# A change to a kernel

A Trainium2 kernel in Tile for eight cores. Each change is traced through the code before it is run; then its result is given, and at the end why.

## The inputs

From the reference program:

~~~python
kernel_name = 'mk_recurrent_d1_jaxref_r4_39b83b'
_drawn_inputs = setup_float32
def setup_float32(seed: int=0):
    np.random.seed(seed)
    _w = jnp.asarray
    def _L0_attn_setup():
        import jax, jax.numpy as jnp
        import numpy as np
        import math
        DIM = 256
        HEADS = 16
        HEAD_DIM = DIM // HEADS
        B, N = (1, 1024)
        key = jax.random.key(0)
        k1, k2, k3, k4 = jax.random.split(key, 4)
        content = jax.random.normal(k1, (B, N, DIM), dtype=jnp.float32)
        Wq = jnp.eye(DIM, dtype=jnp.float32) + 0.02 * jax.random.normal(k2, (DIM, DIM), dtype=jnp.float32)
        Wk = jnp.eye(DIM, dtype=jnp.float32) + 0.02 * jax.random.normal(k3, (DIM, DIM), dtype=jnp.float32)
        Wv = jnp.eye(DIM, dtype=jnp.float32) + 0.02 * jax.random.normal(k4, (DIM, DIM), dtype=jnp.float32)
        return {'content': content, 'Wq': Wq, 'Wk': Wk, 'Wv': Wv}
    _L0_attn_in = _L0_attn_setup()
    def _L0_ffn_setup():
        import jax, jax.numpy as jnp
        import numpy as np
        BLOCK = 16
        _GRID = jnp.array([0.0, 0.5, 1.0, 1.5, 2.0, 3.0, 4.0, 6.0], dtype=jnp.float32)
        _MID = jnp.array([0.25, 0.75, 1.25, 1.75, 2.5, 3.5, 5.0], dtype=jnp.float32)
        def fp4_quant_dequant(x):
            shape = x.shape
            xb = x.reshape(shape[:-1] + (shape[-1] // BLOCK, BLOCK))
            scale = jnp.max(jnp.abs(xb), axis=-1, keepdims=True) / 6.0
            scale = jnp.maximum(scale, jnp.float32(1e-12))
            xn = xb / scale
            idx = jnp.searchsorted(_MID, jnp.abs(xn))
            q = _GRID[idx] * jnp.sign(xn) * scale
            return q.reshape(shape)
        def fp4_linear(x, w):
            xq = fp4_quant_dequant(x)
            wq = fp4_quant_dequant(w)
            return jnp.einsum('bsk,nk->bsn', xq, wq)
        key = jax.random.key(0)
        k1, k2, k3, k4 = jax.random.split(key, 4)
        H, I = (256, 704)
        x = jax.random.normal(k1, (4, 1024, H), dtype=jnp.float32)
        w_gate = jax.random.normal(k2, (I, H), dtype=jnp.float32) * 0.02
        w_up = jax.random.normal(k3, (I, H), dtype=jnp.float32) * 0.02
        w_down = jax.random.normal(k4, (H, I), dtype=jnp.float32) * 0.02
        return {'x': x, 'w_gate': w_gate, 'w_up': w_up, 'w_down': w_down}
    _L0_ffn_in = _L0_ffn_setup()
    _d = {'L0_attn_content': _L0_attn_in['content'], 'L0_attn_Wq': _L0_attn_in['Wq'], 'L0_attn_Wk': _L0_attn_in['Wk'], 'L0_attn_Wv': _L0_attn_in['Wv'], 'L0_ffn_w_gate': _L0_ffn_in['w_gate'], 'L0_ffn_w_up': _L0_ffn_in['w_up'], 'L0_ffn_w_down': _L0_ffn_in['w_down']}
    _x0 = _d['L0_attn_content']
    _d['L0_attn_content'] = jax.random.normal(jax.random.fold_in(jax.random.key(0), 1), (4, 2048, 256), dtype=_x0.dtype)
    del _x0
    return _d
def setup_float32(seed=0):
    import zlib
    import numpy as np
    out = dict(_drawn_inputs(seed))
    spreads = {}
    factors = {'L0_attn_Wq': 8.0,
     'L0_attn_Wk': 8.0,
     'L0_attn_Wv': 8.0,
     'L0_ffn_w_gate': 8.0,
     'L0_ffn_w_up': 8.0,
     'L0_ffn_w_down': 8.0}
    for name, (base, spread) in spreads.items():
        noise = np.random.default_rng([zlib.crc32(name.encode()), seed]).standard_normal(out[name].shape)
        drawn = base * np.exp(spread * noise) if base else spread * noise
        out[name] = jnp.asarray(drawn.astype(out[name].dtype))
    for name, factor in factors.items():
        out[name] = (out[name] * factor).astype(out[name].dtype)
    return out
def setup_inputs():
    return {k: jnp.asarray(v).astype(jnp.bfloat16) for k, v in setup_float32(0).items()}
~~~

## The kernel

This version passes the check below. Parts that the changes do not touch are left out, as marked.

~~~python
from concourse import mybir
import concourse.bass as bass
dt = mybir.dt
A = mybir.AluOpType
AF = mybir.ActivationFunctionType
AX = mybir.AxisListType
EN = mybir.EngineType
BF, F16, F32, U32 = dt.bfloat16, dt.float16, dt.float32, dt.uint32
ALL = [list(range(8))]
SHIFT = 60.0
AUX = 16.0
WS = 64.0
def input_shard_spec():
    return {
        "L0_attn_content": (("core_a", "core_b"), None, None),
        "L0_attn_Wq": (None, "hbm"),
        "L0_attn_Wk": (None, "hbm"),
        "L0_attn_Wv": (None, "hbm"),
        "L0_ffn_w_gate": ("hbm", None),
        "L0_ffn_w_up": ("hbm", None),
        "L0_ffn_w_down": (None, "hbm"),
    }
def kernel(tc, ins, outs):
# ... lines 24 to 26 left out
    V, S, T, G = nc.vector, nc.scalar, nc.tensor, nc.gpsimd
    xd = x[0, :, :].rearrange("(t p) f -> p t f", p=128)
    RW = (128, 128, 96)
    with (
        tc.sbuf_pool(name="const", bufs=1) as cp,
        tc.sbuf_pool(name="work", bufs=2) as wp,
        tc.sbuf_pool(name="quant", bufs=4) as qp,
        tc.sbuf_pool(name="pp", bufs=4) as ppool,
        tc.sbuf_pool(name="mdp", bufs=10) as mdp,
        tc.psum_pool(name="ps", bufs=2) as ps,
        tc.psum_pool(name="pm", bufs=1) as pm,
    ):
        xs = cp.tile([128, 16, 256], BF, name="xs")
        for c in range(4):
            (nc.sync, nc.scalar)[c % 2].dma_start(out=xs[:, 4 * c : 4 * c + 4, :], in_=xd[:, 4 * c : 4 * c + 4, :])
        wraw = cp.tile([128, 2, 3, 128], BF, name="wraw")
        for i, n in enumerate(("L0_attn_Wk", "L0_attn_Wq", "L0_attn_Wv")):
            G.dma_start(out=wraw[:, :, i, :], in_=ins[n][:, :].rearrange("(k p) c -> p k c", p=128))
        wgr = cp.tile([128, 2, 3, 256], BF, name="wgr")
# ... lines 46 to 50 left out
        wdr = cp.tile([128, 2, 352], BF, name="wdr")
        nc.sync.dma_start(out=wdr[:, 0, :], in_=ins["L0_ffn_w_down"][bass.ds(j * 128, 128), :])
        nc.sync.dma_start(out=wdr[:, 1, :], in_=ins["L0_ffn_w_down"][bass.ds(128 - j * 128, 128), :])
        xres = cp.tile([128, 16, 128], BF, name="xres")
# ... lines 55 to 57 left out
        id16 = cp.tile([128, 128], F16, name="id16")
        idbf = cp.tile([128, 128], BF, name="idbf")
        idf = cp.tile([128, 128], F32, name="idf")
        tri = cp.tile([128, 128], BF, name="tri")
        eps = cp.tile([128, 1], F32, name="eps")
        wpad = cp.tile([128, 2, 2, 2, 4, 32], F16, name="wpad")
        wkv = cp.tile([128, 2, 2, 128], F16, name="wkv")
        va = cp.tile([128, 16, 8, 17], BF, name="va")
        mp = [cp.tile([128, 4, 4, 32], F16, name=f"mp{i}") for i in range(2)]
        ksp = cp.tile([128, 2, 4, 32], F16, name="ksp")
        blk = cp.tile([128, 4], BF, name="blk")
        hq = [cp.tile([128, 384], BF, name=f"hq{i}") for i in range(2)]
        kb = cp.tile([128, 1], F32, name="kb")
        V.memset(eps[:], 1e-5)
        G.memset(idf[:], 1.0)
        G.affine_select(out=idf[:], in_=idf[:], pattern=[[-1, 128]], base=0, channel_multiplier=1,
                        compare_op=A.is_equal, fill=0.0)
        V.memset(wpad[:], 0.0)
        idv = idf[:].rearrange("p (h r) -> p h r", h=4)
        dume = cp.tile([128, 1], F32, name="dume")
        xn = cp.tile([128, 16, 256], F16, name="xn", tag="E0")
        xnT = cp.tile([128, 2, 2048], F16, name="xnT", tag="E1")
        KT = cp.tile([128, 2, 2048], F16, name="KT")
        QT = cp.tile([128, 2, 2048], F16, name="QT")
        ktok = cp.tile([128, 16, 128], F16, name="ktok")
        k2 = cp.tile([128, 16, 64], F32, name="k2", tag="E2")
        st = cp.tile([128, 16, 6], F32, name="st")
        mv = cp.tile([128, 16, 2], F32, name="mv")
        sd = cp.tile([128, 16], F32, name="sd")
        rstd = cp.tile([128, 16], F32, name="rstd")
        nmr = cp.tile([128, 16], F32, name="nmr")
        nk = cp.tile([128, 16, 8], F32, name="nk")
        nmx = cp.tile([128, 4], F32, name="nmx")
        nb = cp.tile([128, 4, 4], F32, name="nb")
        kbst = cp.tile([128, 4, 4, 16], F16, name="kbst")
        ksT = cp.tile([128, 2, 128], F16, name="ksT")
        s16 = cp.tile([128, 16, 8, 16], BF, name="s16")
        gg = cp.tile([128, 16, 128], BF, name="gg")
        def stats(c):
            for t in range(4 * c, 4 * c + 4):
                V.bn_stats(out=st[:, t, :], in_=xs[:, t, :])
            for t in range(4 * c, 4 * c + 4):
                V.bn_aggr(out=mv[:, t, :], in_=st[:, t, :])
        def sqrt(c):
            cs = slice(4 * c, 4 * c + 4)
            S.activation(sd[:, cs], mv[:, cs, 1], AF.Sqrt, bias=eps[:], scale=1.0)
        def norm(c):
            cs = slice(4 * c, 4 * c + 4)
            V.reciprocal(rstd[:, cs], sd[:, cs])
            V.scalar_tensor_tensor(out=nmr[:, cs], in0=mv[:, cs, 0], scalar=-1.0, in1=rstd[:, cs], op0=A.mult, op1=A.mult)
            for u in range(4):
                t = 4 * c + u
                (V if u < 2 else G).tensor_scalar(out=xn[:, t, :], in0=xs[:, t, :], scalar1=rstd[:, t : t + 1],
                                                  scalar2=nmr[:, t : t + 1], op0=A.mult, op1=A.add)
        hp = {}
        def trans(c):
            p = hp["t", c] = pm.tile([128, 2, 512], F16, name="pt", tag=("mi", "acc")[c % 2])
            for u in range(4):
                for k in range(2):
                    T.transpose(p[:, k, 128 * u : 128 * u + 128], xn[:, 4 * c + u, 128 * k : 128 * k + 128], id16[:])
        def evac_x(c):
            S.copy(xnT[:, :, 512 * c : 512 * c + 512], hp["t", c][:])
        def proj_T(o, i, g, c):
            for k in range(2):
                T.matmul(o, lhsT=wpad[:, k, i, g, :, :].rearrange("p h r -> p (h r)"),
                         rhs=xnT[:, k, 512 * c : 512 * c + 512], start=(k == 0), stop=(k == 1))
        def proj_tok(o, i, c):
            for u in range(4):
                for k in range(2):
                    T.matmul(o[:, 128 * u : 128 * u + 128], lhsT=xnT[:, k, 512 * c + 128 * u : 512 * c + 128 * u + 128],
                             rhs=wkv[:, k, i, :], start=(k == 0), stop=(k == 1))
        def evac_K(o, g, c):
            S.activation(KT[:, g, 512 * c : 512 * c + 512], o, AF.Identity, bias=kb[:], scale=1.0)
        def evac_V(o, c):
            S.copy(va[:, 4 * c : 4 * c + 4, :, 0:16], o.rearrange("p (t h d) -> p t h d", t=4, d=16))
        def ktok_pe(c):
            p = hp["k", c] = ps.tile([128, 3, 512], F32, name="pj", tag="sc")
            proj_tok(p[:, 1, :], 0, c)
        def ktok_out(c):
            p = hp["k", c][:, 1, :].rearrange("p (t f) -> p t f", t=4)
            S.activation(k2[:, 4 * c : 4 * c + 4, :], p[:, :, 0:64], AF.Square)
            S.copy(ktok[:, 4 * c : 4 * c + 4, :], p)
        def KT_pe(c):
            proj_T(hp["k", c][:, 0, :], 0, 0, c)
        def KT_out(c):
            evac_K(hp["k", c][:, 0, :], 0, c)
        def sel_norm(g, c):
            V.tensor_reduce(out=nk[:, 4 * c : 4 * c + 4, 4 * g : 4 * g + 4],
                            in_=k2[:, 4 * c : 4 * c + 4, :].rearrange("p t (h d) -> p t h d", d=16), op=A.add, axis=AX.X)
        def pick(n_out, k_out, n_in, k_in):
            o1 = wp.tile([128, 4, 4], F16, name="oh", tag="oh")
            k1 = wp.tile([128, 4, 4, 16], F16, name="kso", tag="kso")
            V.tensor_reduce(out=n_out, in_=n_in.rearrange("p t h -> p h t"), op=A.max, axis=AX.X)
            V.tensor_tensor(out=o1[:], in0=n_in, in1=n_out.unsqueeze(1).to_broadcast([128, 4, 4]), op=A.is_ge)
            V.tensor_tensor(out=k1[:], in0=k_in, in1=o1[:].unsqueeze(3).to_broadcast([128, 4, 4, 16]), op=A.mult)
            with nc.allow_low_precision(reason="one key per row is selected: a sum of one non-zero term"):
                V.tensor_reduce(out=k_out, in_=k1[:].rearrange("p t h d -> p h d t"), op=A.add, axis=AX.X)
        def sel_pick(g, c):
            ts = slice(4 * c, 4 * c + 4)
            pick(nb[:, c, :], kbst[:, c, :, :], nk[:, ts, 4 * g : 4 * g + 4],
                 ktok[:, ts, 64 * g : 64 * g + 64].rearrange("p t (h d) -> p t h d", d=16))
        def sel_final(g):
            pick(nmx[:], ksp[:, g, :, 0:16], nb[:], kbst[:])
        def sel_T(g, p):
            T.transpose(p, ksp[:, g, :, :].rearrange("p h r -> p (h r)"), id16[:])
        units = [(0, 0), (0, 1), (0, 2), (1, 0), (1, 1), (1, 2), (0, 3), (1, 3)]
        class StandIn:
            def __init__(self, n):
                self.n, (self.g, self.qt) = n, units[n]
                self.mx = wp.tile([128, 4, 4], F32, name="mx", tag="mx")
                self.m2 = wp.tile([128, 4, 4], F32, name="m2", tag="m2")
                self.sel = wp.tile([128, 4, 4], F32, name="sel", tag="sel")
                self.pr = wp.tile([128, 512], BF, name="pr", tag="pr")
                self.cs = slice(512 * self.qt, 512 * self.qt + 512)
            def prod(self):
                V.tensor_tensor(out=self.pr[:], in0=QT[:, self.g, self.cs], in1=KT[:, self.g, self.cs], op=A.mult)
            def self_pe(self, p):
                for q0 in range(4):
                    T.matmul(p[:, q0, :], lhsT=self.pr[:, 128 * q0 : 128 * q0 + 128], rhs=blk[:], start=True, stop=True)
            def self_out(self, p):
                V.tensor_copy(self.sel[:], p.rearrange("p q h -> p h q"))
            def s1_pe(self, p, h):
                for q0 in range(4):
                    b = 512 * self.qt + 128 * q0
                    T.matmul(p[:, q0, :], lhsT=QT[32 * h : 32 * h + 32, self.g, b : b + 128],
                             rhs=ksT[32 * h : 32 * h + 32, self.g, :], start=True, stop=True, tile_position=(32 * h, 0))
            def s1_max(self, p, h):
                V.tensor_reduce(out=self.mx[:, h, :], in_=p, op=A.max, axis=AX.X)
            def small(self):
                m = mp[self.n % 2]
                V.tensor_tensor(out=self.mx[:], in0=self.mx[:], in1=self.sel[:], op=A.max)
                V.tensor_scalar(out=self.mx[:], in0=self.mx[:], scalar1=-1.0 / AUX, scalar2=-SHIFT / AUX, op0=A.mult, op1=A.add)
                V.tensor_copy(m[:, :, :, 16], self.mx[:].rearrange("p h q -> p q h"))
                V.tensor_tensor(out=m[:, :, :, 17], in0=self.mx[:].rearrange("p h q -> p q h"), in1=m[:, :, :, 16], op=A.subtract)
            def mp_T(self, p):
                for q0 in range(4):
                    T.transpose(p[:, 128 * q0 : 128 * q0 + 128], mp[self.n % 2][:, q0, :, :].rearrange("p h r -> p (h r)"), id16[:])
            def add(self, p):
                o = QT[:, self.g, self.cs]
                V.tensor_tensor(out=o, in0=p, in1=o, op=A.add)
        si = StandIn(0)
        def head():
            wr = lambda i, g: wraw[:, :, i, 64 * g : 64 * g + 64].rearrange("p k (h d) -> p k h d", d=16)
            def wcopy(g):
                for k in range(2):
                    S.copy(wpad[:, k, 0, g, :, 0:16], wr(0, g)[:, k])
                    S.activation(wpad[:, k, 1, g, :, 0:16], wr(1, g)[:, k], AF.Copy, scale=0.25)
# ... lines 205 to 214 left out
            trans(1)
            evac_x(0)
            ktok_pe(0)
            sqrt(2)
# ... lines 219 to 224 left out
            ktok_pe(1)
            trans(2)
            norm(3)
            KT_pe(0)
            V.tensor_reduce(out=kb[:], in_=idv[:, :, 16:20], op=A.add, axis=AX.XY)
            V.tensor_scalar(out=kb[:], in0=kb[:], scalar1=AUX, scalar2=None, op0=A.mult)
            ktok_out(1)
            evac_x(2)
            KT_out(0)
            p = hp["k", 0][:, 2, :]
            proj_T(p, 1, 0, 0)
            trans(3)
            S.activation(dume[:], eps[:], AF.Exp)
            KT_pe(1)
            ktok_pe(2)
            S.copy(QT[:, 0, 0:512], p)
            evac_x(3)
            ktok_out(2)
            KT_out(1)
            ktok_pe(3)
            KT_pe(2)
            for c in range(2):
                sel_norm(0, c)
                sel_pick(0, c)
            G.memset(ksp[:], 0.0)
            for m in mp:
                G.memset(m[:], 0.0)
            blkf = cp.tile([128, 4], F32, name="blkf")
            V.tensor_reduce(out=blkf[:], in_=idv[:, :, 0:16], op=A.add, axis=AX.X)
            V.tensor_copy(blk[:], blkf[:])
            si.prod()
            ktok_out(3)
            KT_out(2)
            KT_pe(3)
            for c in range(2, 4):
                sel_norm(0, c)
                sel_pick(0, c)
            sel_final(0)
            KT_out(3)
            G.memset(va[:, :, :, 16:17], 1.0)
            S.copy(wkv[:, :, 1, :], wraw[:, :, 2, :])
            psf = pm.tile([128, 4, 4], F32, name="psf", tag="acc")
            si.self_pe(psf[:])
            si.self_out(psf[:])
            p = ps.tile([128, 3, 512], F32, name="pj", tag="sc")
            proj_T(p[:, 1, :], 1, 0, 1)
            S.copy(QT[:, 0, 512:1024], p[:, 1, :])
            proj_tok(p[:, 0, :], 1, 0)
            evac_V(p[:, 0, :], 0)
            proj_tok(p[:, 2, :], 1, 1)
            evac_V(p[:, 2, :], 1)
            pk = pm.tile([128, 128], F16, name="pks", tag="mi")
            sel_T(0, pk[:])
            V.tensor_copy(ksT[:, 0, :], pk[:])
            for h in range(4):
                p1 = pm.tile([128, 4, 128], F32, name="s1", tag=("acc", "mi")[h % 2])
                si.s1_pe(p1[:], h)
                si.s1_max(p1[:], h)
            p = ps.tile([128, 3, 512], F32, name="pj", tag="sc")
            proj_tok(p[:, 1, :], 1, 2)
            evac_V(p[:, 1, :], 2)
            proj_tok(p[:, 2, :], 1, 3)
            evac_V(p[:, 2, :], 3)
            wcopy(1)
            si.small()
            pq = pm.tile([128, 512], F16, name="pmT", tag="mi")
            si.mp_T(pq[:])
            si.add(pq[:])
            G.tensor_copy(idbf[:], idf[:])
# ... lines 294 to 298 left out
        wgT = cp.tile([128, 2, 2, 352], F16, name="wgT")
        wdT = cp.tile([128, 3, 256], BF, name="wdT")
        xqT = cp.tile([128, 2, 2048], F16, name="xqT")
        def quant(dst, src, P, nb, post, pool, v=None):
            s3 = src.rearrange("p (b e) -> p b e", e=16)
            am = qp.tile([128, nb], F32, name="am", tag="am")
            sc = qp.tile([128, nb], F32, name="qsc", tag="sc")
            iv = qp.tile([128, nb], F32, name="qiv", tag="iv")
            if v is None:
                v = qp.tile([128, nb, 16], F32, name="qv", tag="qv")
            m = qp.tile([128, nb, 16], F32, name="qm", tag="qm")
            n = nb * 16
            bc = lambda a: a[0:P, :].unsqueeze(2).to_broadcast([P, nb, 16])
            V.tensor_reduce(out=am[0:P, :], in_=s3, op=A.max, axis=AX.X, apply_absolute_value=True)
            V.tensor_scalar(out=sc[0:P, :], in0=am[0:P, :], scalar1=1.0 / 6.0, scalar2=1e-12, op0=A.mult, op1=A.max)
            V.tensor_scalar(out=am[0:P, :], in0=sc[0:P, :], scalar1=1.0 + 2.0**-22, scalar2=None, op0=A.mult)
            V.reciprocal(iv[0:P, :], am[0:P, :])
            V.tensor_scalar(out=sc[0:P, :], in0=sc[0:P, :], scalar1=-post, scalar2=None, op0=A.mult)
            if pool:
                G.tensor_tensor(out=v[0:P], in0=s3, in1=bc(iv), op=A.mult)
                yield "D", 1.2 * n + 400, 2
            else:
                yield "D", 1.2 * n + 400, 0
                V.tensor_tensor(out=v[0:P], in0=s3, in1=bc(iv), op=A.mult)
                yield "D", 1.1 * n + 60, 0
            V.tensor_scalar(out=m[0:P].bitcast(U32), in0=v[0:P].bitcast(U32), scalar1=0x7F800000, scalar2=0x00400000,
                            op0=A.bitwise_and, op1=A.bitwise_or)
            V.tensor_scalar(out=m[0:P], in0=m[0:P], scalar1=1.5, scalar2=2.0**22, op0=A.max, op1=A.mult)
            yield "D", 1.1 * n + 120, 0
            V.tensor_tensor(out=v[0:P], in0=v[0:P], in1=m[0:P], op=A.add)
            V.tensor_tensor(out=m[0:P], in0=m[0:P], in1=v[0:P], op=A.subtract)
            yield "D", 2.2 * n + 120, 0
            if pool:
                G.tensor_tensor(out=dst.rearrange("p (b e) -> p b e", e=16), in0=m[0:P], in1=bc(sc), op=A.mult)
                yield "D", 0, 2
            else:
                V.tensor_tensor(out=dst.rearrange("p (b e) -> p b e", e=16), in0=m[0:P], in1=bc(sc), op=A.mult)
                yield "D", 1.1 * n + 60, 1
        def mi(shape, dtype, name):
            return pm.tile(shape, dtype, name=name, tag="mi")
        lock = set()
        done = set()
        seen = set()
        def g_gate_up(i):
            wq = cp.tile([128, 3, 256], F16, name="wq", tag=f"wq{i}")
            yield from quant(wq[:, 0:2, :].rearrange("p a b -> p (a b)"),
                             wgr[:, i, 0:2, :].rearrange("p a b -> p (a b)"), 128, 32, WS, i == 1)
            yield from quant(wq[0:96, 2, :], wgr[0:96, i, 2, :], 96, 16, WS, i == 1)
            yield "P", 700, 1
            p = mi([128, 2, 352], F16, "pw")
            for k in range(2):
                for r in range(3):
                    T.transpose(p[:, k, 128 * r : 128 * r + RW[r]], wq[0 : RW[r], r, 128 * k : 128 * k + 128],
                                id16[0 : RW[r], 0 : RW[r]])
            yield "E", 800, 1
            V.tensor_copy(wgT[:, :, i, :], p[:])
            done.add(f"w{i}")
        def g_down():
            wq2 = cp.tile([128, 2, 352], BF, name="wq2", tag="wq0")
            yield from quant(wq2[:].rearrange("p a b -> p (a b)"), wdr[:].rearrange("p a b -> p (a b)"), 128, 44, 1.0, True)
            yield "P", 700, 1
            p = mi([128, 3, 256], BF, "pw2")
            for r in range(3):
                for k in range(2):
                    T.transpose(p[0 : RW[r], r, 128 * k : 128 * k + 128], wq2[:, k, 128 * r : 128 * r + RW[r]], idbf[:])
            yield "E", 900, 1
            V.tensor_copy(wdT[:, 0:2, :], p[:, 0:2, :])
            V.tensor_copy(wdT[0:96, 2, :], p[0:96, 2, :])
            done.add("w2")
        def g_xq(c):
            xq = wp.tile([128, 4, 256], F16, name="xq", tag="xq")
            for u in range(2):
                x32 = qp.tile([128, 32, 16], F32, name="x32", tag="qv")
# ... lines 372 to 387 left out
        def g_tok(t):
# ... lines 389 to 395 left out
            th = qp.tile([128, 22, 16], F32, name="th", tag="qv")
            th_ = th[:].rearrange("p a b -> p (a b)")
            yield "A", 0, 1
            S.activation(th_, p[:], AF.Tanh, scale=0.5 / WS)
            yield "E", 450, 1
            V.scalar_tensor_tensor(out=th_, in0=th_, scalar=1.0, in1=p[:], op0=A.add, op1=A.mult)
            yield "P", 590, 0
            p = mi([128, 352], F32, "pu")
            for k in range(2):
                T.matmul(p[:], lhsT=xqT[:, k, 128 * t : 128 * t + 128], rhs=wgT[:, k, 1, :], start=(k == 0), stop=(k == 1))
            yield "E", 450, 1
            V.scalar_tensor_tensor(out=th_, in0=th_, scalar=0.5 / (WS * WS), in1=p[:], op0=A.mult, op1=A.mult)
            yield from quant(hq[t % 2][:, 0:352], th_, 128, 22, 1.0, True, th)
            yield "P", 330, 1
            p = mi([128, 3, 128], BF, "ph")
            for r in range(3):
                T.transpose(p[:, r, :], hq[t % 2][:, 128 * r : 128 * r + 128], idbf[:])
            yield "E", 470, 1
            hT = wp.tile([128, 3, 128], BF, name="hT", tag="hT")
            V.tensor_copy(hT[:], p[:])
            yield "P", 640, 2
            p = mi([128, 256], F32, "py")
            for r in range(3):
                T.matmul(p[:], lhsT=hT[0 : RW[r], r, :], rhs=wdT[0 : RW[r], r, :], start=(r == 0), stop=(r == 2))
            if c not in yo:
                yo[c] = wp.tile([128, 4, 128], F32, name="yo", tag="yo")
                yp[c] = wp.tile([128, 4, 128], BF, name="yp", tag="yp")
# ... lines 423 to 426 left out
        def g_y(c):
# ... lines 428 to 432 left out
            ye = cp.tile([128, 8, 512], BF, name="ye", tag=f"E{c % 2}")
# ... lines 434 to 440 left out
            ys = wp.tile([128, 512], F32, name="ys", tag="ys")
            V.tensor_tensor(out=ys[:], in0=ye[:, bass.ds(partner, 1), :].rearrange("p a f -> p (a f)"),
                            in1=yo[c][:].rearrange("p t c -> p (t c)"), op=A.add)
            yield "A", 0, 1
            ty = wp.tile([128, 512], F32, name="ty", tag="ty")
            S.activation(ty[:], ys[:], AF.Tanh, scale=0.5)
            yield "D", 600, 1
# ... lines 448 to 451 left out
        def g_proj():
            def one(i, g, c):
                p = mi([128, 512], F32, "pj2")
                proj_T(p[:], i, g, c)
                return p
            for c in range(2, 4):
                if c == 3:
                    yield "P", 870, 0
                p = one(1, 0, c)
                yield "E", 600, 1
                V.tensor_copy(QT[:, 0, 512 * c : 512 * c + 512], p[:])
                done.add(f"q{c}")
# ... lines 464 to 514 left out
        pieces = [[0, 3], [1, 4], [2, 5], [6], [7]]
        unit_done = set()
        def g_emit(ps_):
            g0, qt = units[ps_[0]]
            W = 64 * len(ps_)
            sl = slice(4 * qt, 4 * qt + 4)
            cs = slice(64 * g0, 64 * g0 + W)
            o = cp.tile([128, 4, W], BF, name="o16", tag=f"o{ps_[0]}")
            e = cp.tile([128, 8, 4, W], BF, name="ev", tag=f"ev{ps_[0]}")
            V.tensor_tensor(out=o[:], in0=s16[:, sl, :, :].rearrange("p q h d -> p q (h d)")[:, :, cs], in1=gg[:, sl, cs], op=A.mult)
            V.scalar_tensor_tensor(out=o[:], in0=o[:], scalar=0.5, in1=xres[:, sl, cs], op0=A.mult, op1=A.add)
            e2 = e[:].rearrange("p r q c -> p r (q c)")
            yield "D", 600, 0
            while lock:
                yield "D", 0, 1
            lock.add(1)
            with tc.collective(replica_groups=ALL, shared_outs=[e2], sems=1) as cc:
                inc = cc.remote_dma_broadcast_einops(e2, o[:].rearrange("p q c -> p (q c)"),
                                                     remote_sem=cc.sems[0], repeat="R p f -> S p R f")
                if ps_[0] != 7:
                    yield "D", 0, 6
                cc.wait_inc(cc.sems[0], inc, acquire=[e2])
            lock.clear()
            for b in range(4):
                for jj in range(2):
                    c0 = 128 * jj + 64 * g0
                    nc.sync.dma_start(
                        out=out[b, 512 * qt : 512 * qt + 512, c0 : c0 + W].rearrange("(q p) c -> p q c", p=128),
                        in_=e[:, 2 * b + jj, :, :])
            yield "D", 1000, 1
        def order(qt):
            zone = list(range(4 * qt, 4 * qt + 4))
            rest = [k for k in range(16) if k not in zone]
            return rest[:4] + zone + rest[4:]
        items = [(u, kb_, h) for u in range(8) for kb_ in order(units[u][1]) for h in range(4)]
        tiles = [items[i : i + 3] for i in range(0, len(items), 3)]
        accs, masks, touched = {}, {}, set()
        def make_masks(i, pt):
            for n, (u, kb_, h) in enumerate(tiles[i]):
                z = kb_ - 4 * units[u][1]
                if 0 <= z <= 3:
                    md = mdp.tile([128, 128], BF, name="md", tag="md")
                    V.tensor_tensor(out=md[:], in0=pt[:, n, 128 * z : 128 * z + 128], in1=tri[:], op=A.mult)
                    masks[u, kb_, h] = md
        def av(u, kb_, h, P):
            g, qt = units[u]
            hh = 4 * g + h
            if u not in accs:
                accs[u] = pm.tile([128, 4, 4, 17], F32, name="acc", tag="acc")
# ... lines 564 to 579 left out
        def finish_unit(u):
            g, qt = units[u]
            acc = accs[u]
            rd = wp.tile([128, 4, 4], F32, name="rd", tag="rd")
            V.reciprocal(rd[:], acc[:, :, :, 16])
            V.tensor_tensor(out=s16[:, 4 * qt : 4 * qt + 4, 4 * g : 4 * g + 4, :], in0=acc[:, :, :, 0:16],
                            in1=rd[:].unsqueeze(3).to_broadcast([128, 4, 4, 16]), op=A.mult)
            unit_done.add(u)
        class Task:
            def __init__(self, gen, start=0, bank=False):
                self.gen, self.kind, self.cost, self.ready, self.bank = gen, "D", 0, start, bank
        tasks = []
        state = {"bank": None, "dve": 0.0, "pe": 0.0}
        def resume(tk, i, arg=None):
            try:
                kind, cost, lag = tk.gen.send(arg) if arg is not None else next(tk.gen)
            except StopIteration:
                if state["bank"] is tk:
                    state["bank"] = None
                tasks.remove(tk)
                return
            if kind in "DPQ" and state["bank"] is tk:
                state["bank"] = None
            tk.kind, tk.cost, tk.ready = kind, cost, i + lag
        def dve_turn(i, kinds, budget):
            for tk in list(tasks):
                while tk in tasks and tk.kind in kinds and tk.ready <= i and (tk.kind != "D" or state["dve"] < budget):
                    if tk.kind in "ED":
                        state["dve"] += tk.cost
                    was = tk.kind
                    resume(tk, i)
        def free_heads(i):
            return set(range(4)) - {h for _, _, h in tiles[i]} if i < n_t else set(range(4))
        def pe_turn(i):
            if state["bank"] is not None:
                return
            for tk in tasks:
                if tk.kind == "Q" and tk.ready <= i + 1 and free_heads(i + 1) & s1_left[id(tk)]:
                    state["bank"] = tk
                    return
                if tk.kind == "P" and tk.ready <= i and state["pe"] < 300:
                    state["bank"] = tk
                    state["pe"] += tk.cost
                    resume(tk, i)
                    return
        def row_turn(i):
            tk = state["bank"]
            if tk is not None and tk.kind == "Q":
                h = min(free_heads(i) & s1_left[id(tk)])
                s1_left[id(tk)].remove(h)
                resume(tk, i, h)
        proj = Task(g_proj())
        proj.kind, proj.cost = "P", 870
        tasks.append(proj)
        started = {0}
        queue = [g_gate_up(0), g_gate_up(1), g_xq(0), g_down()]
# ... lines 636 to 641 left out
        ffn_tasks = []
        emitted = 0
        pend = []
        n_t = len(tiles)
        fin_q = []
        need_first = [min(i for i, it in enumerate(tiles) if any(a[0] == u for a in it)) for u in range(8)]
        s1_left = {}
        with tc.manual_schedule(engines={EN.PE, EN.Activation, EN.DVE, EN.Pool}):
            head()
            i = 0
            while True:
# ... lines 653 to 655 left out
                if live:
# ... lines 657 to 662 left out
                    sc = ps.tile([128, len(tiles[i]), 512], F32, name="sct", tag="sc")
# ... lines 664 to 669 left out
                    pt = ppool.tile([128, len(tiles[i]), 512], BF, name="P", tag="P")
# ... lines 671 to 673 left out
                budget_av = []
                while pend and (pend[0][0] <= i - 2):
# ... lines 676 to 678 left out
                    for n, (u, kb_, h) in its:
                        if (ii, n) in touched:
                            continue
                        if u not in accs and fin_q and fin_q[-1][1] == i:
# ... lines 683 to 692 left out
                dve_turn(i, "A", 0)
                for u, i0 in list(fin_q):
                    if u not in unit_done:
                        finish_unit(u)
                        state["dve"] += 500
                dve_turn(i, "E", 0)
                if live:
                    make_masks(i - 1, pend[-2][1]) if i > 0 and len(pend) > 1 and pend[-2][0] == i - 1 else None
                    state["dve"] += 200
                elif pend and pend[-1][0] == i - 1:
                    make_masks(i - 1, pend[-1][1])
                while len(ffn_tasks) < 5 and queue:
# ... lines 705 to 710 left out
                ffn_tasks = [t for t in ffn_tasks if t in tasks]
# ... lines 712 to 723 left out
~~~

## The check

Each version is built for the chip and then run in the instruction-level simulator with its race detector on. The run must end, and the outputs must be finite and agree with the reference within bounds. A version can fail by a data race, a semaphore race, a deadlock, NaN or inf, wrong values, a read of memory that it has not written, or a refusal by the build. The simulator fills memory that was never written with NaN and refuses most reads of bytes that still belong to an earlier tile. Tile gives a tile its slot at its first write; tiles of one tag take their slots in the order in which the code first writes them, while other ready work may be reordered; a deadlock over slots is found when the kernel is built. The race detector takes semaphore waits and drains, with what follows from them, as order. Queue order serves between TensorE's matmuls and transposes, except in the row-tile case below; on another engine it does not order a compute instruction's write after an earlier compute instruction's read, whatever the distance. It also counts as data races, when nothing orders them, two engines on one PSUM bank and 32-partition quadrant, reads included; two matmuls from different row tiles of one tiling mode into one bank and quadrant; and two Pool instructions in which different Q7 cores both read or both write the same 16 partitions, the cores being counted from each operand's start partition. A wait on an engine's compute instruction covers its earlier compute instructions. Most reads of SBUF or PSUM bytes last written under another tensor's name are refused, padding included.

## Change 1, to the kernel above

~~~diff
--- before.py
+++ after.py
@@ -30,13 +30,13 @@
     with (
         tc.sbuf_pool(name="const", bufs=1) as cp,
         tc.sbuf_pool(name="work", bufs=2) as wp,
-        tc.sbuf_pool(name="quant", bufs=4) as qp,
-        tc.sbuf_pool(name="pp", bufs=4) as ppool,
-        tc.sbuf_pool(name="mdp", bufs=10) as mdp,
+        tc.sbuf_pool(name="quant", bufs=5) as qp,
+        tc.sbuf_pool(name="pp", bufs=5) as ppool,
+        tc.sbuf_pool(name="mdp", bufs=14) as mdp,
         tc.psum_pool(name="ps", bufs=2) as ps,
         tc.psum_pool(name="pm", bufs=1) as pm,
     ):
-        xs = cp.tile([128, 16, 256], BF, name="xs")
+        xs = cp.tile([128, 16, 256], BF, name="xs", tag="E4")
         for c in range(4):
             (nc.sync, nc.scalar)[c % 2].dma_start(out=xs[:, 4 * c : 4 * c + 4, :], in_=xd[:, 4 * c : 4 * c + 4, :])
         wraw = cp.tile([128, 2, 3, 128], BF, name="wraw")
@@ -66,7 +66,7 @@
         mp = [cp.tile([128, 4, 4, 32], F16, name=f"mp{i}") for i in range(2)]
         ksp = cp.tile([128, 2, 4, 32], F16, name="ksp")
         blk = cp.tile([128, 4], BF, name="blk")
-        hq = [cp.tile([128, 384], BF, name=f"hq{i}") for i in range(2)]
+        hq = [cp.tile([128, 384], BF, name=f"hq{i}") for i in range(4)]
         kb = cp.tile([128, 1], F32, name="kb")
         V.memset(eps[:], 1e-5)
         G.memset(idf[:], 1.0)
@@ -130,17 +130,13 @@
             S.activation(KT[:, g, 512 * c : 512 * c + 512], o, AF.Identity, bias=kb[:], scale=1.0)
         def evac_V(o, c):
             S.copy(va[:, 4 * c : 4 * c + 4, :, 0:16], o.rearrange("p (t h d) -> p t h d", t=4, d=16))
-        def ktok_pe(c):
-            p = hp["k", c] = ps.tile([128, 3, 512], F32, name="pj", tag="sc")
-            proj_tok(p[:, 1, :], 0, c)
+        def ktok_pe(c, o):
+            hp["k", c] = o
+            proj_tok(o, 0, c)
         def ktok_out(c):
-            p = hp["k", c][:, 1, :].rearrange("p (t f) -> p t f", t=4)
+            p = hp["k", c].rearrange("p (t f) -> p t f", t=4)
             S.activation(k2[:, 4 * c : 4 * c + 4, :], p[:, :, 0:64], AF.Square)
             S.copy(ktok[:, 4 * c : 4 * c + 4, :], p)
-        def KT_pe(c):
-            proj_T(hp["k", c][:, 0, :], 0, 0, c)
-        def KT_out(c):
-            evac_K(hp["k", c][:, 0, :], 0, c)
         def sel_norm(g, c):
             V.tensor_reduce(out=nk[:, 4 * c : 4 * c + 4, 4 * g : 4 * g + 4],
                             in_=k2[:, 4 * c : 4 * c + 4, :].rearrange("p t (h d) -> p t h d", d=16), op=A.add, axis=AX.X)
@@ -214,7 +210,9 @@
             norm(1)
             trans(1)
             evac_x(0)
-            ktok_pe(0)
+            p = ps.tile([128, 3, 512], F32, name="pj", tag="sc")
+            p2 = ps.tile([128, 3, 512], F32, name="pj", tag="sc")
+            ktok_pe(0, p[:, 0, :])
             sqrt(2)
             stats(3)
             norm(2)
@@ -222,28 +220,26 @@
             ktok_out(0)
             sqrt(3)
             wcopy(0)
-            ktok_pe(1)
             trans(2)
+            ktok_pe(1, p[:, 1, :])
             norm(3)
-            KT_pe(0)
             V.tensor_reduce(out=kb[:], in_=idv[:, :, 16:20], op=A.add, axis=AX.XY)
             V.tensor_scalar(out=kb[:], in0=kb[:], scalar1=AUX, scalar2=None, op0=A.mult)
+            evac_x(2)
             ktok_out(1)
-            evac_x(2)
-            KT_out(0)
-            p = hp["k", 0][:, 2, :]
-            proj_T(p, 1, 0, 0)
             trans(3)
-            S.activation(dume[:], eps[:], AF.Exp)
-            KT_pe(1)
-            ktok_pe(2)
-            S.copy(QT[:, 0, 0:512], p)
+            ktok_pe(2, p[:, 2, :])
+            proj_T(p2[:, 1, :], 0, 0, 0)
             evac_x(3)
             ktok_out(2)
-            KT_out(1)
-            ktok_pe(3)
-            KT_pe(2)
-            for c in range(2):
+            ktok_pe(3, p2[:, 0, :])
+            ktok_out(3)
+            proj_T(p2[:, 2, :], 1, 0, 0)
+            evac_K(p2[:, 1, :], 0, 0)
+            S.copy(QT[:, 0, 0:512], p2[:, 2, :])
+            p = ps.tile([128, 3, 512], F32, name="pj", tag="sc")
+            proj_T(p[:, 0, :], 0, 0, 1)
+            for c in range(3):
                 sel_norm(0, c)
                 sel_pick(0, c)
             G.memset(ksp[:], 0.0)
@@ -252,44 +248,38 @@
             blkf = cp.tile([128, 4], F32, name="blkf")
             V.tensor_reduce(out=blkf[:], in_=idv[:, :, 0:16], op=A.add, axis=AX.X)
             V.tensor_copy(blk[:], blkf[:])
+            sel_norm(0, 3)
+            sel_pick(0, 3)
+            sel_final(0)
             si.prod()
-            ktok_out(3)
-            KT_out(2)
-            KT_pe(3)
-            for c in range(2, 4):
-                sel_norm(0, c)
-                sel_pick(0, c)
-            sel_final(0)
-            KT_out(3)
+            evac_K(p[:, 0, :], 0, 1)
+            S.activation(dume[:], eps[:], AF.Exp)
             G.memset(va[:, :, :, 16:17], 1.0)
-            S.copy(wkv[:, :, 1, :], wraw[:, :, 2, :])
+            pk = pm.tile([128, 128], F16, name="pks", tag="mi")
+            sel_T(0, pk[:])
+            V.tensor_copy(ksT[:, 0, :], pk[:])
             psf = pm.tile([128, 4, 4], F32, name="psf", tag="acc")
             si.self_pe(psf[:])
             si.self_out(psf[:])
-            p = ps.tile([128, 3, 512], F32, name="pj", tag="sc")
-            proj_T(p[:, 1, :], 1, 0, 1)
-            S.copy(QT[:, 0, 512:1024], p[:, 1, :])
-            proj_tok(p[:, 0, :], 1, 0)
-            evac_V(p[:, 0, :], 0)
-            proj_tok(p[:, 2, :], 1, 1)
-            evac_V(p[:, 2, :], 1)
-            pk = pm.tile([128, 128], F16, name="pks", tag="mi")
-            sel_T(0, pk[:])
-            V.tensor_copy(ksT[:, 0, :], pk[:])
+            S.copy(wkv[:, :, 1, :], wraw[:, :, 2, :])
             for h in range(4):
-                p1 = pm.tile([128, 4, 128], F32, name="s1", tag=("acc", "mi")[h % 2])
+                p1 = pm.tile([128, 4, 128], F32, name="s1", tag=("mi", "acc")[h % 2])
                 si.s1_pe(p1[:], h)
                 si.s1_max(p1[:], h)
-            p = ps.tile([128, 3, 512], F32, name="pj", tag="sc")
-            proj_tok(p[:, 1, :], 1, 2)
-            evac_V(p[:, 1, :], 2)
-            proj_tok(p[:, 2, :], 1, 3)
-            evac_V(p[:, 2, :], 3)
+            proj_T(p[:, 1, :], 0, 0, 2)
+            evac_K(p[:, 1, :], 0, 2)
+            proj_T(p[:, 2, :], 0, 0, 3)
+            evac_K(p[:, 2, :], 0, 3)
+            p2 = ps.tile([128, 3, 512], F32, name="pj", tag="sc")
+            proj_tok(p2[:, 1, :], 1, 0)
+            evac_V(p2[:, 1, :], 0)
             wcopy(1)
             si.small()
             pq = pm.tile([128, 512], F16, name="pmT", tag="mi")
             si.mp_T(pq[:])
             si.add(pq[:])
+            proj_T(p2[:, 2, :], 1, 0, 1)
+            S.copy(QT[:, 0, 512:1024], p2[:, 2, :])
             G.tensor_copy(idbf[:], idf[:])
             G.memset(tri[:], 1.0)
             G.affine_select(out=tri[:], in_=tri[:], pattern=[[1, 128]], base=0, channel_multiplier=-1,
@@ -309,31 +299,29 @@
             m = qp.tile([128, nb, 16], F32, name="qm", tag="qm")
             n = nb * 16
             bc = lambda a: a[0:P, :].unsqueeze(2).to_broadcast([P, nb, 16])
+            up = 1.0 + 2.0**-21
             V.tensor_reduce(out=am[0:P, :], in_=s3, op=A.max, axis=AX.X, apply_absolute_value=True)
-            V.tensor_scalar(out=sc[0:P, :], in0=am[0:P, :], scalar1=1.0 / 6.0, scalar2=1e-12, op0=A.mult, op1=A.max)
-            V.tensor_scalar(out=am[0:P, :], in0=sc[0:P, :], scalar1=1.0 + 2.0**-22, scalar2=None, op0=A.mult)
-            V.reciprocal(iv[0:P, :], am[0:P, :])
-            V.tensor_scalar(out=sc[0:P, :], in0=sc[0:P, :], scalar1=-post, scalar2=None, op0=A.mult)
-            if pool:
-                G.tensor_tensor(out=v[0:P], in0=s3, in1=bc(iv), op=A.mult)
-                yield "D", 1.2 * n + 400, 2
-            else:
-                yield "D", 1.2 * n + 400, 0
-                V.tensor_tensor(out=v[0:P], in0=s3, in1=bc(iv), op=A.mult)
-                yield "D", 1.1 * n + 60, 0
+            yield "D", 1.1 * n + 60, 0
+            V.tensor_scalar(out=iv[0:P, :], in0=am[0:P, :], scalar1=up / 6.0, scalar2=up * 1e-12, op0=A.mult, op1=A.max)
+            V.tensor_scalar(out=sc[0:P, :], in0=am[0:P, :], scalar1=-post / 6.0, scalar2=-post * 1e-12, op0=A.mult, op1=A.min)
+            yield "D", 200, 0
+            V.reciprocal(iv[0:P, :], iv[0:P, :])
+            G.tensor_tensor(out=v[0:P], in0=s3, in1=bc(iv), op=A.mult)
+            yield "D", 220, 3
             V.tensor_scalar(out=m[0:P].bitcast(U32), in0=v[0:P].bitcast(U32), scalar1=0x7F800000, scalar2=0x00400000,
                             op0=A.bitwise_and, op1=A.bitwise_or)
+            yield "D", 0.55 * n + 60, 0
             V.tensor_scalar(out=m[0:P], in0=m[0:P], scalar1=1.5, scalar2=2.0**22, op0=A.max, op1=A.mult)
-            yield "D", 1.1 * n + 120, 0
+            yield "D", 0.55 * n + 60, 0
             V.tensor_tensor(out=v[0:P], in0=v[0:P], in1=m[0:P], op=A.add)
-            V.tensor_tensor(out=m[0:P], in0=m[0:P], in1=v[0:P], op=A.subtract)
-            yield "D", 2.2 * n + 120, 0
+            yield "D", 1.1 * n + 60, 0
             if pool:
-                G.tensor_tensor(out=dst.rearrange("p (b e) -> p b e", e=16), in0=m[0:P], in1=bc(sc), op=A.mult)
-                yield "D", 0, 2
+                G.tensor_tensor(out=m[0:P], in0=m[0:P], in1=v[0:P], op=A.subtract)
             else:
-                V.tensor_tensor(out=dst.rearrange("p (b e) -> p b e", e=16), in0=m[0:P], in1=bc(sc), op=A.mult)
-                yield "D", 1.1 * n + 60, 1
+                V.tensor_tensor(out=m[0:P], in0=m[0:P], in1=v[0:P], op=A.subtract)
+                yield "D", 1.1 * n + 60, 0
+            G.tensor_tensor(out=dst.rearrange("p (b e) -> p b e", e=16), in0=m[0:P], in1=bc(sc), op=A.mult)
+            yield "D", 0, 2 if pool else 1
         def mi(shape, dtype, name):
             return pm.tile(shape, dtype, name=name, tag="mi")
         lock = set()
@@ -342,8 +330,8 @@
         def g_gate_up(i):
             wq = cp.tile([128, 3, 256], F16, name="wq", tag=f"wq{i}")
             yield from quant(wq[:, 0:2, :].rearrange("p a b -> p (a b)"),
-                             wgr[:, i, 0:2, :].rearrange("p a b -> p (a b)"), 128, 32, WS, i == 1)
-            yield from quant(wq[0:96, 2, :], wgr[0:96, i, 2, :], 96, 16, WS, i == 1)
+                             wgr[:, i, 0:2, :].rearrange("p a b -> p (a b)"), 128, 32, WS, True)
+            yield from quant(wq[0:96, 2, :], wgr[0:96, i, 2, :], 96, 16, WS, True)
             yield "P", 700, 1
             p = mi([128, 2, 352], F16, "pw")
             for k in range(2):
@@ -354,7 +342,7 @@
             V.tensor_copy(wgT[:, :, i, :], p[:])
             done.add(f"w{i}")
         def g_down():
-            wq2 = cp.tile([128, 2, 352], BF, name="wq2", tag="wq0")
+            wq2 = cp.tile([128, 2, 352], BF, name="wq2")
             yield from quant(wq2[:].rearrange("p a b -> p (a b)"), wdr[:].rearrange("p a b -> p (a b)"), 128, 44, 1.0, True)
             yield "P", 700, 1
             p = mi([128, 3, 256], BF, "pw2")
@@ -395,9 +383,9 @@
                 T.matmul(p[:], lhsT=xqT[:, k, 128 * t : 128 * t + 128], rhs=wgT[:, k, 0, :], start=(k == 0), stop=(k == 1))
             th = qp.tile([128, 22, 16], F32, name="th", tag="qv")
             th_ = th[:].rearrange("p a b -> p (a b)")
-            yield "A", 0, 1
+            yield "A", 0, 0
             S.activation(th_, p[:], AF.Tanh, scale=0.5 / WS)
-            yield "E", 450, 1
+            yield "E", 450, 2
             V.scalar_tensor_tensor(out=th_, in0=th_, scalar=1.0, in1=p[:], op0=A.add, op1=A.mult)
             yield "P", 590, 0
             p = mi([128, 352], F32, "pu")
@@ -405,13 +393,13 @@
                 T.matmul(p[:], lhsT=xqT[:, k, 128 * t : 128 * t + 128], rhs=wgT[:, k, 1, :], start=(k == 0), stop=(k == 1))
             yield "E", 450, 1
             V.scalar_tensor_tensor(out=th_, in0=th_, scalar=0.5 / (WS * WS), in1=p[:], op0=A.mult, op1=A.mult)
-            yield from quant(hq[t % 2][:, 0:352], th_, 128, 22, 1.0, True, th)
+            yield from quant(hq[t % 4][:, 0:352], th_, 128, 22, 1.0, True, th)
             yield "P", 330, 1
             p = mi([128, 3, 128], BF, "ph")
             for r in range(3):
-                T.transpose(p[:, r, :], hq[t % 2][:, 128 * r : 128 * r + 128], idbf[:])
+                T.transpose(p[:, r, :], hq[t % 4][:, 128 * r : 128 * r + 128], idbf[:])
             yield "E", 470, 1
-            hT = wp.tile([128, 3, 128], BF, name="hT", tag="hT")
+            hT = qp.tile([128, 3, 128], BF, name="hT", tag="hT")
             V.tensor_copy(hT[:], p[:])
             yield "P", 640, 2
             p = mi([128, 256], F32, "py")
@@ -441,10 +429,10 @@
             ys = wp.tile([128, 512], F32, name="ys", tag="ys")
             V.tensor_tensor(out=ys[:], in0=ye[:, bass.ds(partner, 1), :].rearrange("p a f -> p (a f)"),
                             in1=yo[c][:].rearrange("p t c -> p (t c)"), op=A.add)
-            yield "A", 0, 1
+            yield "A", 0, 2
             ty = wp.tile([128, 512], F32, name="ty", tag="ty")
             S.activation(ty[:], ys[:], AF.Tanh, scale=0.5)
-            yield "D", 600, 1
+            yield "D", 600, 2
             V.scalar_tensor_tensor(out=gg[:, 4 * c : 4 * c + 4, :].rearrange("p t c -> p (t c)"), in0=ty[:], scalar=1.0,
                                    in1=ys[:], op0=A.add, op1=A.mult)
             done.add(f"g{c}")
@@ -454,13 +442,19 @@
                 p = mi([128, 512], F32, "pj2")
                 proj_T(p[:], i, g, c)
                 return p
-            for c in range(2, 4):
-                if c == 3:
+            for c in range(1, 4):
+                if c > 1:
                     yield "P", 870, 0
-                p = one(1, 0, c)
+                    p = one(1, 0, c)
+                    yield "E", 600, 1
+                    V.tensor_copy(QT[:, 0, 512 * c : 512 * c + 512], p[:])
+                    done.add(f"q{c}")
+                    yield "P", 870, 0
+                p = mi([128, 512], F32, "pj2")
+                proj_tok(p[:], 1, c)
                 yield "E", 600, 1
-                V.tensor_copy(QT[:, 0, 512 * c : 512 * c + 512], p[:])
-                done.add(f"q{c}")
+                V.tensor_copy(va[:, 4 * c : 4 * c + 4, :, 0:16], p[:].rearrange("p (t h d) -> p t h d", t=4, d=16))
+                done.add(f"v{c}")
             for c in range(4):
                 yield "P", 870, 0
                 p = one(0, 1, c)
@@ -520,7 +514,7 @@
             sl = slice(4 * qt, 4 * qt + 4)
             cs = slice(64 * g0, 64 * g0 + W)
             o = cp.tile([128, 4, W], BF, name="o16", tag=f"o{ps_[0]}")
-            e = cp.tile([128, 8, 4, W], BF, name="ev", tag=f"ev{ps_[0]}")
+            e = cp.tile([128, 8, 4, W], BF, name="ev", tag=("E2", "E3", "E4", "ev3", "ev4")[pieces.index(ps_)])
             V.tensor_tensor(out=o[:], in0=s16[:, sl, :, :].rearrange("p q h d -> p q (h d)")[:, :, cs], in1=gg[:, sl, cs], op=A.mult)
             V.scalar_tensor_tensor(out=o[:], in0=o[:], scalar=0.5, in1=xres[:, sl, cs], op0=A.mult, op1=A.add)
             e2 = e[:].rearrange("p r q c -> p r (q c)")
@@ -602,12 +596,15 @@
                 state["bank"] = None
             tk.kind, tk.cost, tk.ready = kind, cost, i + lag
         def dve_turn(i, kinds, budget):
-            for tk in list(tasks):
-                while tk in tasks and tk.kind in kinds and tk.ready <= i and (tk.kind != "D" or state["dve"] < budget):
-                    if tk.kind in "ED":
-                        state["dve"] += tk.cost
-                    was = tk.kind
-                    resume(tk, i)
+            again = True
+            while again:
+                again = False
+                for tk in list(tasks):
+                    if tk.kind in kinds and tk.ready <= i and (tk.kind != "D" or state["dve"] < budget):
+                        if tk.kind in "ED":
+                            state["dve"] += tk.cost
+                        resume(tk, i)
+                        again = tk.kind == "D" and tk.cost > 0 or again
         def free_heads(i):
             return set(range(4)) - {h for _, _, h in tiles[i]} if i < n_t else set(range(4))
         def pe_turn(i):
@@ -644,6 +641,7 @@
         pend = []
         n_t = len(tiles)
         fin_q = []
+        ptiles = {}
         need_first = [min(i for i, it in enumerate(tiles) if any(a[0] == u for a in it)) for u in range(8)]
         s1_left = {}
         with tc.manual_schedule(engines={EN.PE, EN.Activation, EN.DVE, EN.Pool}):
@@ -671,15 +669,19 @@
                 row_turn(i)
                 if live:
                     pend.append((i, pt))
-                budget_av = []
-                while pend and (pend[0][0] <= i - 2):
+                    ptiles[i] = pt
+                for u, i0 in fin_q:
+                    if u not in unit_done:
+                        finish_unit(u)
+                        state["dve"] += 500
+                while pend and (pend[0][0] <= i - 3):
                     ii, pp_ = pend[0]
                     stop = False
                     its = list(enumerate(tiles[ii]))
                     for n, (u, kb_, h) in its:
                         if (ii, n) in touched:
                             continue
-                        if u not in accs and fin_q and fin_q[-1][1] == i:
+                        if u not in accs and u > 0 and u - 1 not in unit_done:
                             stop = True
                             break
                         touched.add((ii, n))
@@ -690,24 +692,17 @@
                     pend.pop(0)
                 if live:
                     S.activation(pt[:], sc[:], AF.Exp)
-                dve_turn(i, "A", 0)
-                for u, i0 in list(fin_q):
-                    if u not in unit_done:
-                        finish_unit(u)
-                        state["dve"] += 500
                 dve_turn(i, "E", 0)
-                if live:
-                    make_masks(i - 1, pend[-2][1]) if i > 0 and len(pend) > 1 and pend[-2][0] == i - 1 else None
-                    state["dve"] += 200
-                elif pend and pend[-1][0] == i - 1:
-                    make_masks(i - 1, pend[-1][1])
-                while len(ffn_tasks) < 5 and queue:
+                if i - 2 in ptiles:
+                    make_masks(i - 2, ptiles.pop(i - 2))
+                while len(ffn_tasks) < 7 and queue:
                     tk = Task(queue.pop(0), i)
                     ffn_tasks.append(tk)
                     tasks.append(tk)
                 ffn_tasks = [t for t in ffn_tasks if t in tasks]
                 dve_turn(i, "D", 1250)
                 pe_turn(i)
+                dve_turn(i, "A", 0)
                 ffn_tasks = [t for t in ffn_tasks if t in tasks]
                 if emitted < len(pieces) and f"g{units[pieces[emitted][0]][1]}" in done and set(pieces[emitted]) <= unit_done:
                     tasks.insert(0, Task(g_emit(pieces[emitted]), i))
~~~

### Trace

1. Hunks in the diff's order.
 - Pools: `quant` 4 to 5, `pp` 4 to 5, `mdp` 10 to 14. `xs` takes tag `E4`.
 - `hq`: two tiles become four, indexed `t % 4`.
 - `ktok_pe(c, o)` takes its PSUM slice; `KT_pe` and `KT_out` go.
 - `head`: projections re-banked over `p`, `p2`, a third and a fourth `sc` tile; `s1` tags start at `mi`; V chunks 1 to 3 leave `head`.
 - `quant`: scale computed in one step, more yields, more work on Pool.
 - `wq2` gets its own tag; `hT` moves to `qp`; lags change in `g_tok` and `g_y`.
 - `g_proj` writes `va` chunks 1 to 3.
 - `ev` takes tags `E2`, `E3`, `E4`.
 - `dve_turn` becomes round-robin; `finish_unit` moves before `av`; `av` lag 2 becomes 3; masks come from `ptiles` at `i - 2`; 7 tasks instead of 5; the `A` turn moves last.

2. PSUM slots in `head`. An `sc` tile is 3 banks, two slots make 6, and `mi` and `acc` make 8. The first `p` holds ktok 0, 1, 2 in banks 0, 1, 2. `p2` holds ktok 3, K chunk 0 and Q chunk 0. The third tile's first write is `proj_T(p[:, 0, :], 0, 0, 1)`, and `ktok_out(2)`, the last reader of the first `p`, stands above it. The fourth tile's first write is `proj_tok(p2[:, 1, :], 1, 0)`, below `ktok_out(3)`, `evac_K(p2[:, 1, :], 0, 0)` and the copy of `p2[:, 2, :]`. Each slot's old readers precede its new writer, so no cycle forms here.

3. The `mi` and `acc` tags. `trans(2)` and `evac_x(2)` use `mi`; `trans(3)` and `evac_x(3)` use `acc`. Then come `pk` in `mi` (read by the `ksT` copy), `psf` in `acc` (read by `self_out`), `s1` for h=0..3 in mi, acc, mi, acc (each read by `s1_max`), and `pq` in `mi`. `trans(3)` in `acc` needs an `evac_x(1)`, which is among the omitted `head` lines. Row tiles h=0 and h=2 share bank `mi`, but the Vector reduction between them orders them.

4. Does `head` read anything early? `si.prod` needs K and Q chunk 0, and both are evacuated above it. `sel_final` writes `ksp` after `G.memset(ksp[:], 0.0)`. `sel_T` follows `sel_final`, and `ksT` is written before `s1_pe`. `wkv[:, :, 1, :]` is copied before `proj_tok(p2[:, 1, :], 1, 0)`. `kb` is computed before the first `evac_K`. Several `start` groups in one bank, as in `proj_tok`, run one after another. The Trainium skill's PSUM page says that a first matmul clears bits and not data, so finished columns keep their values.

5. Is `va` written before `av` reads it? Unit 0 has the order 4,5,6,7,0,1,2,3,8..., so tile 0 reads key block 4, which is V chunk 1. `av` for tile 0 runs at i=3 (`<= i - 3`). `proj` is a `P` task with ready 0. At i=0 `pe_turn` traces `proj_tok(p[:], 1, 1)` and it yields `"E", 600, 1`. At i=1 the `E` turn writes `va[:, 4:8, :, 0:16]`. That is two trips early. Chunk 2 is first read in tile 10 (items 30 to 32) at i=13, and chunk 3 in tile 16 (items 48 to 50) at i=19. `g_proj` produces Q2, V2, Q3, V3 next. With one `P` per trip V2 lands at i=3 and V3 at i=5; with one per three trips, about 7 and 13. The order holds with margin. The reset of `state["pe"]` is not printed.

6. Accumulator turnover. Tile 21 holds item 63 (unit 0) and items 64, 65 (unit 1). At item 64 `u - 1 not in unit_done` holds, so it stops. The next trip runs `finish_unit(0)` first, then writes the new `acc`. The reader of the old tile always precedes the writer of the new one.

7. P tiles and masks. Tile ii gets masks at i=ii+2 and `av` at ii+3, or ii+4 after a stop. The write of P tile i needs tile i-5, which is read by i-1 at the latest, and `av` stands above the `Exp` in the trip. Five slots suffice. At most a few tiles of three masks live at once, against 14. After the last tile `i - 2 in ptiles` still calls `make_masks` at n_t+1, and `av` runs at n_t+2.

8. End of the loop. Unit 7 is now finished one trip after its last `av`. Does the loop end before that? The exit test lies in the omitted tail. A test on `emitted` or on the tasks together with the units would hold; one on `pend` and `tasks` alone would not. The printed lines do not decide it.

9. `quant` arithmetic. `iv` = max(am·up/6, up·1e-12), then its reciprocal. `sc` = min(-post·am/6, -post·1e-12), which is the negative of the old positive scale. `m - (v + m)` is the rounded `v` negated, so signs cancel as before. `up` grows from 1+2^-22 to 1+2^-21, a relative shift of about 5e-7 that still sends ties downward. Pool operands are all in SBUF and start at partition 0, so each Q7 core keeps its own partitions.

10. Slots of `qp` with 7 tasks. `sc`, `qv` and `qm` have 5. The early quantisers in the printed queue line are gate 0, gate 1, xq 0 and down, which is four; later tasks depend on omitted queue lines. A `g_tok` holds bank `mi` for about 2+1+1+1 trips in all, and its scale lives about 4 to 5 trips, so toks overlap by about two. Five slots look enough, though a sixth live quantiser would be a slot cycle at build.

11. `hq[t % 4]`: columns 352:384 are transposed unwritten by `quant`. Their initialisation is not printed; a loop over `hq` would cover four tiles. Tok t+4 reaches its `quant` behind tok t in bank priority.

12. Shared tags. `k2` (4096 bytes) gives way to `ev` of units 0 and 3, needed only after tile 85, while group 1 selection is due before tile 64. `xs` gives way to `ev` of units 2 and 5, after about tile 128. The omitted `g_xq` may read `xs` but should be done by then. Space: growth is 5632+528+2304+3072+1024+1536+1408, about 15.5 KB. Sharing frees 8192 and 4096. The net is about 3 KB on a visible total near 197 KB, against 208 KiB.

13. `dve_turn`: `again` is set only after a resume, so each pass makes progress and the loop ends. `A` with lag 0 runs right after `pe_turn`, behind its matmuls. Kinds `A` and `E` keep the bank, so no second `mi` tile is written in between.

14. Weighing: no printed line yields a certain fault. The remaining risks are the loop exit, the `hq` padding and a slot cycle in `qp`, in that order of doubt. The riskiest new access is the `va` read, and the `V.tensor_copy(va...)` of chunk 1 is traced at i=1, ahead of the first `av` at i=3. The forecast is that the version passes.

Verdict before the run: it passes the check (chance of passing: 69 in 100).

### Result

The version passed the check.

## Why change 1 passed

A near version was refused by the build:

~~~text
ValueError: Not enough space for pool "mdp" with 3.5 kb per partition, max_allocated=0 in MemoryType.SB. There was 2.28125 kb per partition left
Pool allocated at kernel.py:41
~~~

From that version to this one:

~~~diff
--- before.py
+++ after.py
@@ -37,5 +37,5 @@
         tc.psum_pool(name="pm", bufs=1) as pm,
     ):
-        xs = cp.tile([128, 16, 256], BF, name="xs")
+        xs = cp.tile([128, 16, 256], BF, name="xs", tag="E4")
         for c in range(4):
             (nc.sync, nc.scalar)[c % 2].dma_start(out=xs[:, 4 * c : 4 * c + 4, :], in_=xd[:, 4 * c : 4 * c + 4, :])
@@ -515,5 +515,5 @@
             cs = slice(64 * g0, 64 * g0 + W)
             o = cp.tile([128, 4, W], BF, name="o16", tag=f"o{ps_[0]}")
-            e = cp.tile([128, 8, 4, W], BF, name="ev", tag=f"ev{ps_[0]}")
+            e = cp.tile([128, 8, 4, W], BF, name="ev", tag=("E2", "E3", "E4", "ev3", "ev4")[pieces.index(ps_)])
             V.tensor_tensor(out=o[:], in0=s16[:, sl, :, :].rearrange("p q h d -> p q (h d)")[:, :, cs], in1=gg[:, sl, cs], op=A.mult)
             V.scalar_tensor_tensor(out=o[:], in0=o[:], scalar=0.5, in1=xres[:, sl, cs], op0=A.mult, op1=A.add)
~~~

The version could most easily have broken on SBUF space. The pools and tiles grow by 15,504 bytes per partition, before padding: 6160 for the fifth `quant` buffer, 2304 for `hT`, 3072 for `pp`, 1024 for `mdp`, 1536 for `hq` and 1408 for `wq2`.

The near version has the same growth but keeps `xs` and every `ev{ps_[0]}` in slots of their own. Its message says that `mdp` needs 3.5 kb (14 x 256 bytes) and 2.28125 kb were left, so it was 1248 bytes short.

The differing lines put `xs` and the third `ev`, 8192 bytes each, in `E4`, and `k2` (4096) and the first `ev` (8192) in `E2`. With `bufs=1`, as in `const`, a tag is as large as its largest tile, so 8192 + 4096 = 12,288 bytes are freed. That leaves about 11,040 bytes after `mdp`, more if an unprinted tile shares `E3`.

The deciding rule is the build's, shown by the message: every pool must fit in the partition.

The new sharing holds because the lifetimes are apart. The first piece, units 0 and 3, is complete only after tile 85, while `k2` serves key selection, which group 1 needs by tile 64. The third piece, units 2 and 5, is complete only after tile 127, which holds the last item of unit 5. The last reads of `xs` and `k2` are partly in omitted lines. The simulator pass settles nothing about the chip.

The trace in hindsight. The forecast was right. Step 12 decided it: its 15.5 KB of growth and the freed 8192 and 4096 bytes recount correctly. Its "visible total near 197 KB" is asserted without a sum.

Step 9 is false in "a relative shift of about 5e-7": going from 1+2^-22 to 1+2^-21 shifts by 2^-22, about 2.4e-7.

The pass settles, for the simulator, the doubts of steps 8, 10 and 11: the loop ends after unit 7, no slot cycle arises in `qp`, and no unwritten `hq` column is read. Steps 3, 5, 8, 10, 11 and 12 leaned in part on left-out lines or estimates. Step 14 named the `va` read as riskiest; step 5 closes it, but the run that failed points at space.

To carry over. When a change deepens pools and also makes tiles share a tag, add up both in bytes, since the sharing may be what lets the last pool fit; then check that the first tile of each shared tag has had its last read before the next is first written.
